# A change to a kernel

A Trainium2 kernel in raw Bass. Each change is traced through the code before it is run; then its result is given, and at the end why.

## The inputs

From the reference program:

~~~python
kernel_name = 'mk_xattn_seq_d1_seqx_r4_342eec'
_drawn_inputs = setup_inputs
def setup_inputs(seed: int=0):
    np.random.seed(seed)
    _w = jnp.asarray
    def _rec_inputs():
        import jax
        import jax.numpy as jnp
        _rk = jax.random.key(seed)
        x = 7.22e-05 + 1 * jax.random.normal(jax.random.fold_in(_rk, 1), (2, 512, 256), jnp.float32)
        _lenS = 512 - jax.random.randint(jax.random.fold_in(_rk, 7), (2,), 0, max(1, 512 // 4) + 1, jnp.int32)
        _lenS2 = 1024 - jax.random.randint(jax.random.fold_in(_rk, 8), (2,), 0, max(1, 1024 // 4) + 1, jnp.int32)
        _ctx_1024P = jax.random.normal(jax.random.fold_in(_rk, 11), (2, 16, 256), jnp.float32)
        _ctx_1024c = jax.random.dirichlet(jax.random.fold_in(_rk, 511), 0.3 * jnp.ones((16,), jnp.float32), (2, 1024))
        _ctx_1024t = jnp.einsum('bsk,bkd->bsd', _ctx_1024c, _ctx_1024P)
        _ctx_1024t = _ctx_1024t * jax.lax.rsqrt(jnp.mean(jnp.square(_ctx_1024t)) + 1e-12) * 0.953939
        ctx_1024 = 4.13588e-05 + 0.999923 * (_ctx_1024t + 0.3 * jax.random.normal(jax.random.fold_in(_rk, 611), (2, 1024, 256), jnp.float32))
        return (x, ctx_1024)
    x, ctx_1024 = _rec_inputs()
    def _L0_xattn_setup():
        import jax, jax.numpy as jnp
        import numpy as np
        N_HEAD, M_DIM, K_DIM, V_DIM = (16, 256, 64, 64)
        LN_EPS = 1e-05
        key = jax.random.key(seed)
        ks = jax.random.split(key, 10)
        B, L = (4, 512)
        q = jax.random.normal(ks[0], (B, L, M_DIM), dtype=jnp.float32)
        k = jax.random.normal(ks[1], (B, L, M_DIM), dtype=jnp.float32)
        v = jax.random.normal(ks[2], (B, L, M_DIM), dtype=jnp.float32)
        s = 1.0 / np.sqrt(M_DIM)
        W_qs = jax.random.normal(ks[3], (M_DIM, N_HEAD * K_DIM), dtype=jnp.float32) * s
        W_ks = jax.random.normal(ks[4], (M_DIM, N_HEAD * K_DIM), dtype=jnp.float32) * s
        W_vs = jax.random.normal(ks[5], (M_DIM, N_HEAD * V_DIM), dtype=jnp.float32) * s
        fc_w = jax.random.normal(ks[6], (N_HEAD * V_DIM, M_DIM), dtype=jnp.float32) * (1.0 / np.sqrt(N_HEAD * V_DIM))
        fc_b = jnp.zeros((M_DIM,), dtype=jnp.float32)
        ln_g = jnp.ones((M_DIM,), dtype=jnp.float32)
        ln_b = jnp.zeros((M_DIM,), dtype=jnp.float32)
        return {'q': q, 'k': k, 'v': v, 'W_qs': W_qs, 'W_ks': W_ks, 'W_vs': W_vs, 'fc_w': fc_w, 'fc_b': fc_b, 'ln_g': ln_g, 'ln_b': ln_b}
    _L0_xattn_all = _L0_xattn_setup()
    _L0_xattn_in = {k: v for k, v in _L0_xattn_all.items() if k in ('W_qs', 'W_ks', 'W_vs', 'fc_w', 'fc_b', 'ln_g', 'ln_b')}
    del _L0_xattn_all
    return {'x': x, 'ctx_1024': ctx_1024, 'L0_xattn_W_qs': _L0_xattn_in['W_qs'], 'L0_xattn_W_ks': _L0_xattn_in['W_ks'], 'L0_xattn_W_vs': _L0_xattn_in['W_vs'], 'L0_xattn_fc_w': _L0_xattn_in['fc_w'], 'L0_xattn_fc_b': _L0_xattn_in['fc_b'], 'L0_xattn_ln_g': _L0_xattn_in['ln_g'], 'L0_xattn_ln_b': _L0_xattn_in['ln_b']}
def setup_inputs(seed=0):
    import zlib
    import numpy as np
    out = dict(_drawn_inputs(seed))
    spreads = {'L0_xattn_fc_b': (0.0, 0.1), 'L0_xattn_ln_g': (1.0, 0.2), 'L0_xattn_ln_b': (0.0, 0.1)}
    factors = {}
    for name, (base, spread) in spreads.items():
        noise = np.random.default_rng([zlib.crc32(name.encode()), seed]).standard_normal(out[name].shape)
        drawn = base * np.exp(spread * noise) if base else spread * noise
        out[name] = jnp.asarray(drawn.astype(out[name].dtype))
    for name, factor in factors.items():
        out[name] = (out[name] * factor).astype(out[name].dtype)
    return out
~~~

## The kernel

This version passes the check below. Parts that the changes do not touch are left out, as marked.

~~~python
import concourse.bass as bass
from concourse import mybir
from contextlib import ExitStack
F32 = mybir.dt.float32
F32R = mybir.dt.float32r
ALU = mybir.AluOpType
ACT = mybir.ActivationFunctionType
AX = mybir.AxisListType
P = 128
B, LQ, LK, D = 2, 512, 1024, 256
HEADS, DH = 16, 64
CC = D // P
PAIRS = HEADS // 2
PHASES = B * PAIRS
QT = LQ // P
KT = LK // P
RUNS = KT // 2
SWEEPS = 2 * QT
FIRST = SWEEPS
EXTRA = 4
BLOCK = 32
GROUPS = PHASES // 2
SCALE = float(DH) ** -0.5
EPS = 1e-5
PRODUCTS = ((0, 0), (0, 1), (1, 0))
TURNS = CC + 2 * CC
PAIR, SINGLE, HEADS = (0, 1), (2,), (3,)
LAST = PHASES - 1
def prepares(n):
    return n + 2 if n + 2 < PHASES else None
def values_of(n):
    return n // 2 + 1 if n // 2 + 1 < GROUPS else None
def turns_second(n):
    return 1 <= n <= TURNS // 2
def sweeps_of(run):
    sweeps = [FIRST + 3 * run + i for i in range(3)] if run < EXTRA else [2 * run + FIRST + EXTRA + i for i in range(2)]
    return [s for s in sweeps if s < SWEEPS * PHASES]
def uses_in_order():
    order = [(("turn", 0, g), (g % 3,)) for g in range(QT)]
    order += [(("q", 0), (1,)), (("turn", 0, 4), (2,)), (("turn", 0, 5), (0,))]
    order += [(("k", 0, 0), HEADS), (("k", 0, 1), (2,))]
    order += [(("v", 0, j), (j % 2,)) for j in range(QT)]
    order += [(("q", 1), (2,)), (("max", 0), (0,)), (("k", 1, 0), (1,))]
    for n in range(PHASES):
        runs = [sweeps_of(RUNS * n + r) for r in range(RUNS)]
        pairs = [[(("sweep", s), PAIR) for s in sweeps] for sweeps in runs]
        order += pairs[0][:2]
        if n == 0:
            order += [(("k", 1, 1), SINGLE)]
        if prepares(n):
            order += [(("q", n + 2), (0,) if n == 0 else SINGLE), (("k", n + 2, 0), (1,) if n == 0 else (0,))]
        if turns_second(n):
            order += [(("turn", 1, 2 * (n - 1)), (1,))]
        if prepares(n):
            order += [(("k", n + 2, 1), SINGLE)]
        order += pairs[0][2:] + pairs[1][:2]
        if n:
            order += [(("den", n - 1), SINGLE)]
        order += pairs[1][2:] + pairs[2][:2]
        if values_of(n):
            order += [(("v", values_of(n), 2 * (n % 2)), SINGLE)]
        if turns_second(n):
            order += [(("turn", 1, 2 * (n - 1) + 1), (0,))]
        if values_of(n):
            order += [(("v", values_of(n), 2 * (n % 2) + 1), (1,))]
        if n >= 2:
            order += [(("out", n - 2, 0), (0,)), (("out", n - 2, 1), SINGLE)]
        order += pairs[2][2:] + pairs[3]
    order += [(("out", LAST - 1, 0), (0,)), (("out", LAST - 1, 1), (1,)), (("den", LAST), SINGLE)]
    return order + [(("out", LAST, t), (t % 2,)) for t in range(QT)]
ORDER = uses_in_order()
PLACE = dict(ORDER)
USE = {key: i for i, key in enumerate(key for key, _ in ORDER if key[0] != "sweep")}
def uses_before():
    holder, before = {}, {}
    for key, banks in ORDER:
        before[key] = sorted({holder[i] for i in banks if i in holder})
        holder.update((i, key) for i in banks)
    return before
BEFORE = uses_before()
def build(nc, x, ctx_in, W_qs, W_ks, W_vs, fc_w, fc_b, ln_g, ln_b, out):
    stack = ExitStack()
    with stack:
        def sb(name, shape, dt=F32):
            return stack.enter_context(nc.sbuf_tensor(name, shape, dt))
        def pb(name, width=512):
            return stack.enter_context(nc.psum_tensor(name, [P, width], F32))
        def sem(name):
            return stack.enter_context(nc.semaphore(name))
# ... lines 90 to 104 left out
        piece = [sb(f"piece{s}", [P, 2, 2, QT]) for s in range(2)]
# ... lines 106 to 120 left out
        ones_r = sb("ones_r", [P, P], F32R)
        stats = sb("stats", [P, B * QT, 6])
        meanvar = sb("meanvar", [P, B * QT, 2])
        rstd = sb("rstd", [P, B * QT])
        st = [pb(f"st{i}", 1024) for i in range(2)]
        heads = pb("heads")
        pair = pb("pair", 1024)
        single = pb("single")
        def st_bank(i, head):
            return st[i][:, head * 512:(head + 1) * 512]
        def bank(key):
            at = PLACE[key]
            if at == HEADS:
                return heads
            return single if at == SINGLE else pair[:, at[0] * 512:(at[-1] + 1) * 512]
        def sweep_banks(s):
            return st[s % 2] if s < FIRST else pair
        x_in = [sem(f"x_in{b}") for b in range(B)]
        ctx_loaded = [sem(f"ctx_loaded{i}") for i in range(2 * B)]
        fcb_in, wqk_in, wv_in, wo_in, gb_in, stored = (
            sem(s) for s in ("fcb_in", "wqk_in", "wv_in", "wo_in", "gb_in", "stored"))
        consts_zero, consts = sem("consts_zero"), sem("consts")
        ones_set = sem("ones_set")
# ... lines 144 to 148 left out
        aux_done = sem("aux_done")
# ... lines 150 to 152 left out
        sweep_done, piece_done = sem("sweep_done"), sem("piece_done")
# ... lines 154 to 158 left out
        heads_done, heads_kept, den_kept = sem("heads_done"), sem("heads_kept"), sem("den_kept")
# ... lines 160 to 163 left out
        var_eps, rstd_done = sem("var_eps"), sem("rstd_done")
        centred, ln_done = sem("centred"), sem("ln_done")
        ADDS = KT - 1
        def summed(c):
            n, kt = divmod(c, KT)
            return (ksum_last, max(kt, 1)) if n == LAST else (ksum_done, ADDS * n + max(kt, 1))
        def emptied(key):
            kind, n = key[0], key[1]
            return {
                "turn": lambda: (turned_lo, TURNS * n + key[2] + 1),
                "q": lambda: (qk_lo, 3 * n + 1),
                "k": lambda: (qk_lo, 3 * n + 2 + key[2]),
                "v": lambda: (v_kept, QT * n + key[2] + 1),
                "den": lambda: (den_kept, n + 1),
                "out": lambda: (y_done, 2 * n + key[2] + 1),
                "max": lambda: (negrow_done, n + 1),
                "sweep": lambda: (piece_done, n + 1),
            }[kind]()
        maxima = [nc.dram_tensor(f"maxima{i}", (BLOCK * P,), F32, kind="Internal").ap() for i in range(2)]
        block = stack.enter_context(nc.Block())
        @block.sync
        def _(eng):
            def load_wqk(n):
                at = n % PAIRS * P
                for i, src in enumerate((W_qs, W_ks)):
                    eng.dma_start(wqk_raw[:, i, :, :], src.rearrange("(c p) n -> p c n", p=P)
                                  [:, :, at:at + P]).then_inc(wqk_in, 16)
            def load_wv(g):
                at = g % (GROUPS // B) * 2 * P
                eng.dma_start(wv_raw[:, :, :], W_vs.rearrange("(c p) n -> p c n", p=P)
                              [:, :, at:at + 2 * P]).then_inc(wv_in, 16)
            def load_wo(n):
                at = n % PAIRS * P
                eng.dma_start(wo_raw[:, :], fc_w[at:at + P, :]).then_inc(wo_in, 16)
            def load_x(b):
                eng.dma_start(y[:, b * QT:(b + 1) * QT, :],
                              x[b].rearrange("(p t) d -> p t d", t=QT)).then_inc(x_in[b], 16)
            def load_ctx(b, half):
                t = half * KT // 2
                eng.dma_start(ctx_raw[:, b * KT + t:b * KT + t + KT // 2, :],
                              ctx_in[b].rearrange("(p t) d -> p t d", t=KT)[:, t:t + KT // 2, :]) \
                    .then_inc(ctx_loaded[2 * b + half], 16)
            def row(tile, src):
                return eng.dma_start(tile[:, :], src.rearrange("(a n) -> a n", a=1).broadcast_to([P, D]))
            def spread_max(n):
                eng.wait_ge(neg_turned, n + 1)
                eng.dma_start(maxima[n % 2].rearrange("(j b q) -> b j q", j=BLOCK, b=P // BLOCK),
                              negmax_turned[n % 2][:, :]).then_inc(max_stored, 16)
                eng.wait_ge(max_stored, 16 * (n + 1))
                eng.dma_start(seed[n % 2][:, :, :].rearrange("p h q -> p (h q)"),
                              maxima[n % 2][0:2 * LQ].rearrange("(a n) -> a n", a=1).broadcast_to([P, 2 * LQ])) \
                    .then_inc(seed_in, 16)
# ... lines 216 to 251 left out
        def _(eng):
# ... lines 253 to 258 left out
            def split_wqk(n):
                eng.wait_ge(wqk_in, 32 * (n + 1))
                hi, lo = wqk[n % 2]
                eng.tensor_copy(hi[:, :, :, :], wqk_raw[:, :, :, :]).then_inc(wqk_hi, 1)
                eng.wait_ge(wqk_hi, n + 1)
                eng.tensor_tensor(lo[:, :, :, :], wqk_raw[:, :, :, :], hi[:, :, :, :].bitcast(F32),
                                  ALU.subtract).then_inc(wqk_split, 1)
            def split_wv(g):
                eng.wait_ge(wv_in, 16 * (g + 1))
                eng.tensor_copy(wv[0][:, :, :], wv_raw[:, :, :]).then_inc(wv_hi, 1)
                eng.wait_ge(wv_hi, g + 1)
                eng.tensor_tensor(wv[1][:, :, :], wv_raw[:, :, :], wv[0][:, :, :].bitcast(F32),
                                  ALU.subtract).then_inc(wv_split, 1)
            def split_wo(n):
                eng.wait_ge(wo_in, 16 * (n + 1))
                eng.tensor_copy(wo[0][:, :], wo_raw[:, :]).then_inc(wo_hi, 1)
                eng.wait_ge(wo_hi, n + 1)
                eng.tensor_tensor(wo[1][:, :], wo_raw[:, :], wo[0][:, :].bitcast(F32),
                                  ALU.subtract).then_inc(wo_split, 1)
            def start_y(b):
                eng.wait_ge(aux_done, USE["turn", b, CC - 1] + 1)
                tiles = y[:, b * QT:(b + 1) * QT, :]
                bias = fcb_row[:, :].rearrange("p (o d) -> p o d", o=1).broadcast_to([P, QT, D])
                eng.tensor_tensor(tiles, tiles, bias, ALU.add).then_inc(y_init, 1)
            def add_chunk(n, kt):
                c = KT * n + kt
                eng.wait_ge(exp_done, c + 1)
                if kt == 1 and n >= 2:
                    eng.wait_ge(aux_done, USE["den", n - 2] + 1)
                if kt > 1:
                    eng.wait_ge(ksum_done, ADDS * n + kt - 1)
                left = probs[(c - 1) % 4] if kt == 1 else ksum[n % 2]
                eng.tensor_tensor(ksum[n % 2][:, :, :], left[:, :, :], probs[c % 4][:, :, :],
                                  ALU.add).then_inc(ksum_done, 1)
            def normalise(n):
                eng.wait_ge(heads_kept, n + 1)
                eng.wait_ge(recip_done, QT * (n + 1))
                eng.tensor_tensor(o_norm[:, :], o_raw[:, :], den[:, :], ALU.mult).then_inc(norm_done, 1)
            def heads_lo(n):
                eng.wait_ge(o_hi, n + 1)
                eng.tensor_tensor(o_part[1][:, :], o_norm[:, :], o_part[0][:, :].bitcast(F32),
                                  ALU.subtract).then_inc(o_lo, 1)
            def deviation(t):
                eng.wait_ge(var_done, t + 1)
                eng.tensor_tensor(rstd[:, t:t + 1], meanvar[:, t, 1:2], eps[:, :], ALU.add).then_inc(var_eps, 1)
                eng.wait_ge(var_eps, t + 1)
                eng.tensor_tensor(rstd[:, t:t + 1], rstd[:, t:t + 1], power[:, :], ALU.pow).then_inc(rstd_done, 1)
            def normalise_last(t):
                tokens = slice(t * P, (t + 1) * P)
                eng.wait_ge(heads_kept, PHASES)
                eng.wait_ge(recip_done, QT * LAST + t + 1)
                eng.tensor_tensor(o_norm[:, tokens], o_raw[:, tokens], den[:, tokens],
                                  ALU.mult).then_inc(norm_done, 1)
            def heads_lo_last(t):
                tokens = slice(t * P, (t + 1) * P)
                eng.wait_ge(o_hi, LAST + t + 1)
                eng.tensor_tensor(o_part[1][:, tokens], o_norm[:, tokens], o_part[0][:, tokens].bitcast(F32),
                                  ALU.subtract).then_inc(o_lo, 1)
# ... lines 317 to 325 left out
            start_y(0)
            eng.wait_ge(aux_done, USE["k", 0, 1] + 1)
            split_wqk(2)
            for n in range(PHASES):
                if n >= 2:
                    normalise(n - 2)
                if n % 2 == 0 and n // 2 + 1 < GROUPS:
                    eng.wait_ge(aux_done, USE["v", n // 2, QT - 1] + 1)
                    split_wv(n // 2 + 1)
                if n < LAST:
                    add_chunk(n, 1)
                if n + 3 < PHASES:
                    eng.wait_ge(aux_done, USE["k", n + 1, 1] + 1)
                    split_wqk(n + 3)
                if n < LAST:
                    add_chunk(n, 2)
                    add_chunk(n, 3)
                if n >= 2:
                    heads_lo(n - 2)
                    if n >= 3:
                        eng.wait_ge(aux_done, USE["out", n - 3, 1] + 1)
                    split_wo(n - 2)
                if n == 2:
# ... lines 349 to 355 left out
            heads_lo(LAST - 1)
            eng.wait_ge(aux_done, USE["out", LAST - 2, 1] + 1)
            split_wo(LAST - 1)
            eng.wait_ge(aux_done, USE["out", LAST - 1, 1] + 1)
            split_wo(LAST)
            for t in range(QT):
# ... lines 362 to 364 left out
            heads_lo_last(QT - 1)
            for t in range(QT, B * QT):
                deviation(t)
        @block.tensor
        def _(eng):
            def take(key):
                for other in BEFORE[key]:
                    eng.wait_ge(*emptied(other))
                return bank(key)
            def turn(b, g):
                to = take(("turn", b, g))
                if g < CC:
                    src, tile0, c = y, b * QT, g
                    eng.wait_ge(x_in[b], 16)
                else:
                    half, c = divmod(g - CC, CC)
                    src, tile0 = ctx_raw, b * KT + half * KT // 2
                    eng.wait_ge(ctx_loaded[2 * b + half], 16)
                for i in range(4):
                    last = nc.tensor.transpose(to[:, i * P:(i + 1) * P], src[:, tile0 + i, c * P:(c + 1) * P],
                                               ident[:, :])
                last.then_inc(aux_done, 1)
            def project(key, which, acts, at):
                to = take(key)
                n = key[1]
                for i, (a, b) in enumerate(PRODUCTS):
                    for c in range(CC):
                        last = nc.tensor.matmul(to[:, :], wqk[n % 2][a][:, which, c, :], acts[b][:, c, at:at + 512],
                                                start=(i == 0 and c == 0),
                                                stop=(i == len(PRODUCTS) - 1 and c == CC - 1))
                last.then_inc(aux_done, 1)
            def project_q(n):
                eng.wait_ge(wqk_split, n + 1)
                eng.wait_ge(turned_lo, TURNS * (n // PAIRS) + CC)
                project(("q", n), 0, xT, n // PAIRS * LQ)
            def project_k(n, half):
                eng.wait_ge(turned_lo, TURNS * (n // PAIRS) + CC + CC * (half + 1))
                project(("k", n, half), 1, cT, n // PAIRS * LK + half * 512)
            def project_v(g, j):
                to = take(("v", g, j))
                b = g // (GROUPS // B)
                if j == 0:
                    eng.wait_ge(turned_lo, TURNS * (b + 1))
                    eng.wait_ge(wv_split, g + 1)
                for t in range(2):
                    at = b * LK + (2 * j + t) * P
                    for i, (wp, ap) in enumerate(PRODUCTS):
                        for c in range(CC):
                            last = nc.tensor.matmul(to[:, t * 2 * P:(t + 1) * 2 * P], cT[ap][:, c, at:at + P],
                                                    wv[wp][:, c, :], start=(i == 0 and c == 0),
                                                    stop=(i == len(PRODUCTS) - 1 and c == CC - 1))
                last.then_inc(aux_done, 1)
            def sweep(s):
                n, i = divmod(s, SWEEPS)
                if n >= PHASES:
                    return
                half, qt = divmod(i, QT)
                if qt == 0:
                    eng.wait_ge(qk_hi, 3 * n + 2 + half)
                if s >= FIRST:
                    take(("sweep", s))
                elif s >= 2:
                    eng.wait_ge(piece_done, s - 1)
                qh, kh = q[n % 3][0], k[n % 3][0]
                to = sweep_banks(s)
                for head in range(2):
                    rows = slice(head * DH, (head + 1) * DH)
                    last = nc.tensor.matmul(to[:, head * 512:(head + 1) * 512], qh[rows, qt * P:(qt + 1) * P],
                                            kh[rows, half * 512:(half + 1) * 512], start=True, stop=True)
                last.then_inc(sweep_done, 1)
            def max_rows(n):
                to = take(("max", n))
                eng.wait_ge(wide_done, n + 1)
                nc.tensor.transpose(to[:, 0:P], negmax_wide[:, :], ident[:, :]).then_inc(aux_done, 1)
            def begin_scores(c):
                eng.wait_ge(piece_done, FIRST)
                eng.wait_ge(ones_set, 2)
                eng.wait_ge(negrow_done, 1)
                for head in range(2):
                    rows = slice(head * DH, (head + 1) * DH)
                    nc.tensor.matmul(st_bank(c, head), ones_r[rows, :],
                                     negrow[rows, :, :].rearrange("p t c -> p (t c)"),
                                     start=True, stop=False, skip_group_check=True)
            def scores(c):
# ... lines 449 to 457 left out
                for left, right in ((kh, qh), (kl, qh), (kh, ql)):
                    for head in range(2):
                        rows = slice(head * DH, (head + 1) * DH)
                        last = nc.tensor.matmul(st_bank(c % 2, head), left[rows, keys], right[rows, :],
                                                start=False, stop=left is kh and right is ql, skip_group_check=True)
                last.then_inc(st_done, 1)
            def times_v(c):
                n, kt = divmod(c, KT)
                if kt == 0:
                    eng.wait_ge(v_kept, QT * (n // 2 + 1))
                    if n:
                        eng.wait_ge(heads_kept, n)
                eng.wait_ge(exp_done, c + 1)
                for head in range(2):
                    at = n % 2 * P + head * DH
                    last = nc.tensor.matmul(heads[head * DH:(head + 1) * DH, :], v[n // 2 % 2][:, kt, at:at + DH],
                                            probs[c % 4][:, head, :], start=(kt == 0), stop=(kt == KT - 1))
                if kt == KT - 1:
                    last.then_inc(heads_done, 1)
            def denominators(n):
                to = take(("den", n))
                eng.wait_ge(*summed(KT * n + KT - 1))
                for head in range(2):
                    last = nc.tensor.matmul(to[head * DH:(head + 1) * DH, :], ones[:, :], ksum[n % 2][:, head, :],
                                            start=True, stop=True)
                last.then_inc(aux_done, 1)
            def project_out_last(t):
                to = take(("out", LAST, t))
                if t == 0:
                    eng.wait_ge(wo_split, PHASES)
                eng.wait_ge(o_lo, LAST + t + 1)
                for i, (a, b) in enumerate(PRODUCTS):
                    last = nc.tensor.matmul(to[:, 0:D], o_part[a][:, t * P:(t + 1) * P], wo[b][:, :],
                                            start=(i == 0), stop=(i == len(PRODUCTS) - 1))
                last.then_inc(aux_done, 1)
            def project_out(n, half):
                to = take(("out", n, half))
                if half == 0:
                    eng.wait_ge(o_lo, n + 1)
                    eng.wait_ge(wo_split, n + 1)
                for t in range(2):
                    tokens = slice((2 * half + t) * P, (2 * half + t + 1) * P)
                    for i, (a, b) in enumerate(PRODUCTS):
                        last = nc.tensor.matmul(to[:, t * D:(t + 1) * D], o_part[a][:, tokens], wo[b][:, :],
                                                start=(i == 0), stop=(i == len(PRODUCTS) - 1))
                last.then_inc(aux_done, 1)
            eng.wait_ge(consts, 1)
            for g in range(QT):
# ... lines 506 to 518 left out
            def run(n, r):
                c = KT * n + 2 * r
                sweeps = sweeps_of(RUNS * n + r)
                for s in sweeps[:1]:
                    sweep(s)
                scores(c)
                scores(c + 1)
                for s in sweeps[1:2]:
                    sweep(s)
            for n in range(PHASES):
                run(n, 0)
                if n == 0:
                    project_k(1, 1)
                if prepares(n):
                    project_q(n + 2)
                    project_k(n + 2, 0)
                if turns_second(n):
                    turn(1, 2 * (n - 1))
                if prepares(n):
                    project_k(n + 2, 1)
                for s in sweeps_of(RUNS * n)[2:]:
                    sweep(s)
                run(n, 1)
                for kt in range(4):
                    times_v(KT * n + kt)
                if n:
# ... lines 545 to 547 left out
                run(n, 2)
                if values_of(n):
                    project_v(values_of(n), 2 * (n % 2))
                if turns_second(n):
                    turn(1, 2 * (n - 1) + 1)
                if values_of(n):
                    project_v(values_of(n), 2 * (n % 2) + 1)
                if n >= 2:
                    project_out(n - 2, 0)
                    project_out(n - 2, 1)
                for s in sweeps_of(RUNS * n + 2)[2:]:
                    sweep(s)
                run(n, 3)
                for kt in range(4, KT):
                    times_v(KT * n + kt)
                for s in sweeps_of(RUNS * n + 3)[2:]:
# ... lines 564 to 570 left out
        def _(eng):
            def turn_hi(b, g):
                key = ("turn", b, g)
                eng.wait_ge(aux_done, USE[key] + 1)
                if g < CC:
                    to = xT[0][:, g, b * LQ:(b + 1) * LQ]
                else:
                    half, c = divmod(g - CC, CC)
                    to = cT[0][:, c, b * LK + half * 512:b * LK + (half + 1) * 512]
                nc.scalar.activation(to, bank(key)[:, :], ACT.Copy).then_inc(turned_hi, 1)
            def q_hi(n):
                eng.wait_ge(aux_done, USE["q", n] + 1)
                nc.scalar.activation(q[n % 3][0][:, :], bank(("q", n))[:, :], ACT.Copy, scale=SCALE).then_inc(qk_hi, 1)
            def k_hi(n, half):
                key = ("k", n, half)
                eng.wait_ge(aux_done, USE[key] + 1)
                nc.scalar.activation(k[n % 3][0][:, half * 512:(half + 1) * 512], bank(key)[:, :], ACT.Copy) \
                    .then_inc(qk_hi, 1)
            def keep_v(g, j):
                key = ("v", g, j)
                eng.wait_ge(aux_done, USE[key] + 1)
                nc.scalar.activation(v[g % 2][:, 2 * j:2 * j + 2, :],
                                     bank(key)[:, :].rearrange("p (t n) -> p t n", t=2), ACT.Copy).then_inc(v_kept, 1)
            def keep_heads(n):
                eng.wait_ge(heads_done, n + 1)
                if n:
                    eng.wait_ge(norm_done, n)
                nc.scalar.activation(o_raw[:, :], heads[:, :], ACT.Copy).then_inc(heads_kept, 1)
            def keep_denominators(n):
                eng.wait_ge(aux_done, USE["den", n] + 1)
                if n:
                    eng.wait_ge(norm_done, n)
                nc.scalar.activation(den[:, :], bank(("den", n))[:, :], ACT.Copy).then_inc(den_kept, 1)
            def heads_hi(n):
                eng.wait_ge(norm_done, n + 1)
                nc.scalar.activation(o_part[0][:, :], o_norm[:, :], ACT.Copy).then_inc(o_hi, 1)
            def heads_hi_last(t):
                tokens = slice(t * P, (t + 1) * P)
                eng.wait_ge(norm_done, LAST + t + 1)
                nc.scalar.activation(o_part[0][:, tokens], o_norm[:, tokens], ACT.Copy).then_inc(o_hi, 1)
            def exps(c):
                if c >= 4:
                    eng.wait_ge(*summed(c - 4))
                eng.wait_ge(st_done, c + 1)
                nc.scalar.activation(probs[c % 4][:, :, :], st[c % 2][:, :].rearrange("p (h q) -> p h q", h=2),
                                     ACT.Exp).then_inc(exp_done, 1)
            def seed_scores(c):
                n, kt = divmod(c, KT)
                if n >= PHASES:
                    return
                if kt == 0 or c == 2:
                    eng.wait_ge(seed_in, 16 * (n + 1))
                eng.wait_ge(exp_done, c - 1)
                nc.scalar.activation(st[c % 2][:, :].rearrange("p (h q) -> p h q", h=2), seed[n % 2][:, :, :],
                                     ACT.Copy).then_inc(seeded, 1)
# ... lines 626 to 639 left out
            for n in range(PHASES):
# ... lines 641 to 643 left out
                if n:
                    keep_heads(n - 1)
                if n == 0:
                    k_hi(1, 1)
                if prepares(n):
                    q_hi(n + 2)
                if n:
                    seed_scores(c + 2)
                if prepares(n):
                    k_hi(n + 2, 0)
                if turns_second(n):
                    turn_hi(1, 2 * (n - 1))
                if n:
                    seed_scores(c + 3)
                if prepares(n):
                    k_hi(n + 2, 1)
                if n == 0:
                    seed_scores(2)
# ... lines 662 to 666 left out
                if n >= 2:
                    heads_hi(n - 2)
                if n:
                    keep_denominators(n - 1)
                exps(c + 4)
                exps(c + 5)
                if values_of(n):
                    keep_v(values_of(n), 2 * (n % 2))
                seed_scores(c + 6)
                if turns_second(n):
                    turn_hi(1, 2 * (n - 1) + 1)
                if values_of(n):
                    keep_v(values_of(n), 2 * (n % 2) + 1)
                seed_scores(c + 7)
                exps(c + 6)
                exps(c + 7)
                seed_scores(c + 8)
                seed_scores(c + 9)
            keep_heads(LAST)
            heads_hi(LAST - 1)
# ... lines 687 to 689 left out
        def _(eng):
            nc.vector.memset(ones[:, :], 1.0).then_inc(ones_set, 1)
            nc.vector.memset(negmax_wide[:, :], 0.0).then_inc(neg_zero, 1)
            nc.vector.memset(negmax[:, :].bitcast(F32), 0.0).then_inc(neg_zero, 1)
            nc.vector.memset(ones_r[:, :].bitcast(F32), 1.0).then_inc(ones_set, 1)
            def turn_lo(b, g):
                key = ("turn", b, g)
                if g < CC:
                    hi, lo = (part[:, g, b * LQ:(b + 1) * LQ] for part in xT)
                else:
                    half, c = divmod(g - CC, CC)
                    hi, lo = (part[:, c, b * LK + half * 512:b * LK + (half + 1) * 512] for part in cT)
                eng.wait_ge(turned_hi, TURNS * b + g + 1)
                nc.vector.tensor_tensor(lo, bank(key)[:, :], hi.bitcast(F32), ALU.subtract).then_inc(turned_lo, 1)
            def q_lo(n):
                eng.wait_ge(qk_hi, 3 * n + 1)
                hi, lo = q[n % 3]
                nc.vector.scalar_tensor_tensor(lo[:, :], bank(("q", n))[:, :], SCALE, hi[:, :].bitcast(F32),
                                               ALU.mult, ALU.subtract).then_inc(qk_lo, 1)
            def k_lo(n, half):
                eng.wait_ge(qk_hi, 3 * n + 2 + half)
                hi, lo = (part[:, half * 512:(half + 1) * 512] for part in k[n % 3])
                nc.vector.tensor_tensor(lo, bank(("k", n, half))[:, :], hi.bitcast(F32), ALU.subtract) \
                    .then_inc(qk_lo, 1)
            def pieces(s):
                n, i = divmod(s, SWEEPS)
                if n >= PHASES:
                    return
                half, qt = divmod(i, QT)
                eng.wait_ge(sweep_done, s + 1)
                nc.vector.tensor_reduce(piece[n % 2][:, half, :, qt], sweep_banks(s)[:, :].rearrange("p (h k) -> p h k", h=2),
                                        AX.X, ALU.max, negate=True).then_inc(piece_done, 1)
            def join_max(n):
                eng.wait_ge(piece_done, SWEEPS * (n + 1))
                if n == 0:
                    eng.wait_ge(neg_zero, 2)
                else:
                    eng.wait_ge(neg_turned, n)
                nc.vector.tensor_reduce(negmax[:, 0:2 * QT].rearrange("p (h c) -> p h c", h=2),
                                        piece[n % 2][:, :, :, :].rearrange("p f h t -> p h t f"),
                                        AX.X, ALU.min).then_inc(neg_done, 1)
            def turn_max(n):
                eng.wait_ge(neg_done, n + 1)
                if n >= 2:
                    eng.wait_ge(max_stored, 16 * (n - 1))
                nc.vector.transpose(negmax_turned[n % 2][:, :], negmax[:, :].bitcast(F32)).then_inc(neg_turned, 1)
            def widen_max():
                nc.vector.tensor_copy(negmax_wide[:, :].rearrange("p (h c) -> p h c", h=2)[:, :, 0:QT],
                                      negmax[:, 0:2 * QT].bitcast(F32).rearrange("p (h c) -> p h c", h=2)) \
                    .then_inc(wide_done, 1)
            def mask_max(n):
                eng.wait_ge(aux_done, USE["max", n] + 1)
                eng.wait_ge(consts, 2)
                rows = bank(("max", n))[:, 0:P].rearrange("p (o c) -> p o c", o=1).broadcast_to([P, QT, P])
                nc.vector.tensor_tensor(negrow[:, :, :], rows, mask[:, :, :], ALU.mult).then_inc(negrow_done, 1)
            def reciprocals(n, t):
                part = den[:, t * P:(t + 1) * P]
                eng.wait_ge(den_kept, n + 1)
                nc.vector.reciprocal(part, part).then_inc(recip_done, 1)
            def reciprocals_last(t):
                tokens = slice(t * P, (t + 1) * P)
                eng.wait_ge(aux_done, USE["den", LAST] + 1)
                if t == 0:
                    eng.wait_ge(norm_done, LAST)
                nc.vector.reciprocal(den[:, tokens], bank(("den", LAST))[:, tokens]).then_inc(recip_done, 1)
            def add_chunk(n, kt):
                c = KT * n + kt
                eng.wait_ge(exp_done, c + 1)
                if kt == 1:
                    eng.wait_ge(aux_done, USE["den", n - 2] + 1)
                if kt > 1:
                    eng.wait_ge(ksum_last, kt - 1)
                left = probs[(c - 1) % 4] if kt == 1 else ksum[n % 2]
                nc.vector.tensor_tensor(ksum[n % 2][:, :, :], left[:, :, :], probs[c % 4][:, :, :],
                                        ALU.add).then_inc(ksum_last, 1)
            def add_y(n, half):
                key = ("out", n, half)
                b = n // PAIRS
                eng.wait_ge(aux_done, USE[key] + 1)
                if n % PAIRS == 0:
                    eng.wait_ge(y_init, b + 1)
                else:
                    eng.wait_ge(y_done, 2 * (n - 1) + half + 1)
                tiles = y[:, b * QT + 2 * half:b * QT + 2 * half + 2, :]
                nc.vector.tensor_tensor(tiles, bank(key)[:, :].rearrange("p (t d) -> p t d", d=D), tiles,
                                        ALU.add).then_inc(y_done, 1)
            def add_y_last(t):
                key = ("out", LAST, t)
                eng.wait_ge(aux_done, USE[key] + 1)
                eng.wait_ge(y_done, 2 * (LAST - 1) + t // 2 + 1)
                tile = y[:, QT + t, :]
                nc.vector.tensor_tensor(tile, bank(key)[:, 0:D], tile, ALU.add).then_inc(y_done, 1)
            def row_statistics(t):
                nc.vector.bn_stats(stats[:, t, :], y[:, t, :]).then_inc(stats_done, 1)
            def row_moments(t):
                eng.wait_ge(stats_done, t + 1)
                nc.vector.bn_aggr(meanvar[:, t, :], stats[:, t, :]).then_inc(var_done, 1)
            def centre(t):
                if t == 0:
                    eng.wait_ge(gb_in, 32)
                eng.wait_ge(var_done, t + 1)
                nc.vector.scalar_tensor_tensor(y[:, t, :], y[:, t, :], meanvar[:, t, 0:1], g_row[:, :],
                                               ALU.subtract, ALU.mult).then_inc(centred, 1)
            def scale_rows(t):
                eng.wait_ge(rstd_done, t + 1)
                eng.wait_ge(centred, t + 1)
                nc.vector.scalar_tensor_tensor(y[:, t, :], y[:, t, :], rstd[:, t:t + 1], b_row[:, :],
                                               ALU.mult, ALU.add).then_inc(ln_done, 1)
# ... lines 798 to 812 left out
            for n in range(PHASES):
                s = [sweeps_of(RUNS * n + r) for r in range(RUNS)]
                def adds(first, count):
                    if n == LAST:
                        for kt in range(first, first + count):
                            add_chunk(n, kt)
                for i in s[0][:2]:
                    pieces(i)
                adds(1, 1)
                if n == 0:
                    k_lo(1, 1)
                if prepares(n):
                    q_lo(n + 2)
                    k_lo(n + 2, 0)
                if turns_second(n):
                    turn_lo(1, 2 * (n - 1))
                for i in s[0][2:] + s[1][:2]:
                    pieces(i)
                adds(2, 2)
                if prepares(n):
                    k_lo(n + 2, 1)
                if PAIRS + 2 <= n < PAIRS + 2 + QT:
                    row_statistics(n - PAIRS - 2)
                    row_moments(n - PAIRS - 2)
                if PAIRS + 3 <= n < PAIRS + 3 + QT:
                    centre(n - PAIRS - 3)
                    scale_rows(n - PAIRS - 3)
# ... lines 840 to 850 left out
                    reciprocals(n - 1, 1)
                adds(5, 1)
                if turns_second(n):
                    turn_lo(1, 2 * (n - 1) + 1)
                if n >= 2:
                    add_y(n - 2, 0)
                if n == LAST:
                    reciprocals(n - 1, 2)
                    reciprocals(n - 1, 3)
                for i in s[2][2:] + s[3]:
                    pieces(i)
                adds(6, 2)
                if n >= 2:
                    add_y(n - 2, 1)
                if 0 < n < LAST:
                    reciprocals(n - 1, 2)
                    reciprocals(n - 1, 3)
            add_y(LAST - 1, 0)
            add_y(LAST - 1, 1)
            reciprocals_last(0)
# ... lines 871 to 882 left out
_INS = ['x', 'ctx_1024', 'L0_xattn_W_qs', 'L0_xattn_W_ks', 'L0_xattn_W_vs', 'L0_xattn_fc_w', 'L0_xattn_fc_b',
        'L0_xattn_ln_g', 'L0_xattn_ln_b']
def kernel(**inputs):
# ... lines 886 to 891 left out
    for name in _INS:
        a = _np.ascontiguousarray(inputs[name])
        arrays[f"in_{name}"] = a
        args.append(nc.dram_tensor(f"in_{name}", a.shape, _mybir.dt.from_np(a.dtype), kind="ExternalInput").ap())
    args.append(nc.dram_tensor("out_0", (B, LQ, D), _mybir.dt.float32, kind="ExternalOutput").ap())
# ... lines 897 to 900 left out
~~~

## The check

Each version is built for the chip and then run in the instruction-level simulator with its race detector on. The run must end, and the outputs must be finite and agree with the reference within bounds. A version can fail by a data race, a semaphore race, a deadlock, NaN or inf, wrong values, a read of memory that it has not written, or a refusal by the build. The simulator fills memory that was never written with NaN and refuses most reads of bytes that still belong to an earlier tile.

## Change 1, to the kernel above

~~~diff
--- before.py
+++ after.py
@@ -24,7 +24,7 @@
 EPS = 1e-5
 PRODUCTS = ((0, 0), (0, 1), (1, 0))
 TURNS = CC + 2 * CC
-PAIR, SINGLE, HEADS = (0, 1), (2,), (3,)
+LEFT, RIGHT, SINGLE, HEADS = (1, 0), (1, 2), (2,), (3,)
 LAST = PHASES - 1
 def prepares(n):
     return n + 2 if n + 2 < PHASES else None
@@ -43,28 +43,30 @@
     order += [(("q", 1), (2,)), (("max", 0), (0,)), (("k", 1, 0), (1,))]
     for n in range(PHASES):
         runs = [sweeps_of(RUNS * n + r) for r in range(RUNS)]
-        pairs = [[(("sweep", s), PAIR) for s in sweeps] for sweeps in runs]
+        pairs = [[(("sweep", s), RIGHT if i == 1 else LEFT) for i, s in enumerate(sweeps)] for sweeps in runs]
         order += pairs[0][:2]
         if n == 0:
-            order += [(("k", 1, 1), SINGLE)]
+            order += [(("k", 1, 1), (0,))]
         if prepares(n):
-            order += [(("q", n + 2), (0,) if n == 0 else SINGLE), (("k", n + 2, 0), (1,) if n == 0 else (0,))]
+            order += [(("q", n + 2), SINGLE if n == 0 else (0,))]
         if turns_second(n):
             order += [(("turn", 1, 2 * (n - 1)), (1,))]
         if prepares(n):
-            order += [(("k", n + 2, 1), SINGLE)]
+            order += [(("k", n + 2, 0), (0,) if n == 0 else SINGLE), (("k", n + 2, 1), HEADS)]
         order += pairs[0][2:] + pairs[1][:2]
         if n:
             order += [(("den", n - 1), SINGLE)]
         order += pairs[1][2:] + pairs[2][:2]
         if values_of(n):
-            order += [(("v", values_of(n), 2 * (n % 2)), SINGLE)]
+            order += [(("v", values_of(n), 2 * (n % 2)), (0,))]
         if turns_second(n):
-            order += [(("turn", 1, 2 * (n - 1) + 1), (0,))]
+            order += [(("turn", 1, 2 * (n - 1) + 1), SINGLE)]
+        if n >= 2:
+            order += [(("out", n - 2, 0), (0,))]
         if values_of(n):
             order += [(("v", values_of(n), 2 * (n % 2) + 1), (1,))]
         if n >= 2:
-            order += [(("out", n - 2, 0), (0,)), (("out", n - 2, 1), SINGLE)]
+            order += [(("out", n - 2, 1), SINGLE)]
         order += pairs[2][2:] + pairs[3]
     order += [(("out", LAST - 1, 0), (0,)), (("out", LAST - 1, 1), (1,)), (("den", LAST), SINGLE)]
     return order + [(("out", LAST, t), (t % 2,)) for t in range(QT)]
@@ -75,7 +77,7 @@
     holder, before = {}, {}
     for key, banks in ORDER:
         before[key] = sorted({holder[i] for i in banks if i in holder})
-        holder.update((i, key) for i in banks)
+        holder.update((i, (key, at)) for at, i in enumerate(banks))
     return before
 BEFORE = uses_before()
 def build(nc, x, ctx_in, W_qs, W_ks, W_vs, fc_w, fc_b, ln_g, ln_b, out):
@@ -124,17 +126,19 @@
         rstd = sb("rstd", [P, B * QT])
         st = [pb(f"st{i}", 1024) for i in range(2)]
         heads = pb("heads")
-        pair = pb("pair", 1024)
-        single = pb("single")
+        aux = pb("aux", 3 * 512)
         def st_bank(i, head):
             return st[i][:, head * 512:(head + 1) * 512]
         def bank(key):
             at = PLACE[key]
             if at == HEADS:
                 return heads
-            return single if at == SINGLE else pair[:, at[0] * 512:(at[-1] + 1) * 512]
-        def sweep_banks(s):
-            return st[s % 2] if s < FIRST else pair
+            return aux[:, at[0] * 512:(at[0] + 1) * 512]
+        def sweep_bank(s, head):
+            if s < FIRST:
+                return st_bank(s % 2, head)
+            at = PLACE["sweep", s][head]
+            return aux[:, at * 512:(at + 1) * 512]
         x_in = [sem(f"x_in{b}") for b in range(B)]
         ctx_loaded = [sem(f"ctx_loaded{i}") for i in range(2 * B)]
         fcb_in, wqk_in, wv_in, wo_in, gb_in, stored = (
@@ -167,7 +171,7 @@
         def summed(c):
             n, kt = divmod(c, KT)
             return (ksum_last, max(kt, 1)) if n == LAST else (ksum_done, ADDS * n + max(kt, 1))
-        def emptied(key):
+        def emptied(key, at=0):
             kind, n = key[0], key[1]
             return {
                 "turn": lambda: (turned_lo, TURNS * n + key[2] + 1),
@@ -177,7 +181,7 @@
                 "den": lambda: (den_kept, n + 1),
                 "out": lambda: (y_done, 2 * n + key[2] + 1),
                 "max": lambda: (negrow_done, n + 1),
-                "sweep": lambda: (piece_done, n + 1),
+                "sweep": lambda: (piece_done, 2 * n + 1 + at),
             }[kind]()
         maxima = [nc.dram_tensor(f"maxima{i}", (BLOCK * P,), F32, kind="Internal").ap() for i in range(2)]
         block = stack.enter_context(nc.Block())
@@ -368,8 +372,8 @@
         @block.tensor
         def _(eng):
             def take(key):
-                for other in BEFORE[key]:
-                    eng.wait_ge(*emptied(other))
+                for other, at in BEFORE[key]:
+                    eng.wait_ge(*emptied(other, at))
                 return bank(key)
             def turn(b, g):
                 to = take(("turn", b, g))
@@ -400,20 +404,22 @@
             def project_k(n, half):
                 eng.wait_ge(turned_lo, TURNS * (n // PAIRS) + CC + CC * (half + 1))
                 project(("k", n, half), 1, cT, n // PAIRS * LK + half * 512)
-            def project_v(g, j):
-                to = take(("v", g, j))
+            def project_v(g, j, tiles=(0, 1)):
+                key = ("v", g, j)
+                to = take(key) if 0 in tiles else bank(key)
                 b = g // (GROUPS // B)
                 if j == 0:
                     eng.wait_ge(turned_lo, TURNS * (b + 1))
                     eng.wait_ge(wv_split, g + 1)
-                for t in range(2):
+                for t in tiles:
                     at = b * LK + (2 * j + t) * P
                     for i, (wp, ap) in enumerate(PRODUCTS):
                         for c in range(CC):
                             last = nc.tensor.matmul(to[:, t * 2 * P:(t + 1) * 2 * P], cT[ap][:, c, at:at + P],
                                                     wv[wp][:, c, :], start=(i == 0 and c == 0),
                                                     stop=(i == len(PRODUCTS) - 1 and c == CC - 1))
-                last.then_inc(aux_done, 1)
+                if 1 in tiles:
+                    last.then_inc(aux_done, 1)
             def sweep(s):
                 n, i = divmod(s, SWEEPS)
                 if n >= PHASES:
@@ -424,12 +430,11 @@
                 if s >= FIRST:
                     take(("sweep", s))
                 elif s >= 2:
-                    eng.wait_ge(piece_done, s - 1)
+                    eng.wait_ge(piece_done, 2 * (s - 1))
                 qh, kh = q[n % 3][0], k[n % 3][0]
-                to = sweep_banks(s)
                 for head in range(2):
                     rows = slice(head * DH, (head + 1) * DH)
-                    last = nc.tensor.matmul(to[:, head * 512:(head + 1) * 512], qh[rows, qt * P:(qt + 1) * P],
+                    last = nc.tensor.matmul(sweep_bank(s, head), qh[rows, qt * P:(qt + 1) * P],
                                             kh[rows, half * 512:(half + 1) * 512], start=True, stop=True)
                 last.then_inc(sweep_done, 1)
             def max_rows(n):
@@ -437,7 +442,7 @@
                 eng.wait_ge(wide_done, n + 1)
                 nc.tensor.transpose(to[:, 0:P], negmax_wide[:, :], ident[:, :]).then_inc(aux_done, 1)
             def begin_scores(c):
-                eng.wait_ge(piece_done, FIRST)
+                eng.wait_ge(piece_done, 2 * FIRST)
                 eng.wait_ge(ones_set, 2)
                 eng.wait_ge(negrow_done, 1)
                 for head in range(2):
@@ -465,7 +470,9 @@
                 n, kt = divmod(c, KT)
                 if kt == 0:
                     eng.wait_ge(v_kept, QT * (n // 2 + 1))
-                    if n:
+                    if prepares(n):
+                        eng.wait_ge(*emptied(("k", n + 2, 1)))
+                    else:
                         eng.wait_ge(heads_kept, n)
                 eng.wait_ge(exp_done, c + 1)
                 for head in range(2):
@@ -531,10 +538,12 @@
                     project_k(1, 1)
                 if prepares(n):
                     project_q(n + 2)
-                    project_k(n + 2, 0)
                 if turns_second(n):
                     turn(1, 2 * (n - 1))
                 if prepares(n):
+                    project_k(n + 2, 0)
+                    if n:
+                        eng.wait_ge(heads_kept, n)
                     project_k(n + 2, 1)
                 for s in sweeps_of(RUNS * n)[2:]:
                     sweep(s)
@@ -551,9 +560,12 @@
                 if turns_second(n):
                     turn(1, 2 * (n - 1) + 1)
                 if values_of(n):
-                    project_v(values_of(n), 2 * (n % 2) + 1)
+                    project_v(values_of(n), 2 * (n % 2) + 1, (0,))
                 if n >= 2:
                     project_out(n - 2, 0)
+                if values_of(n):
+                    project_v(values_of(n), 2 * (n % 2) + 1, (1,))
+                if n >= 2:
                     project_out(n - 2, 1)
                 for s in sweeps_of(RUNS * n + 2)[2:]:
                     sweep(s)
@@ -647,12 +659,12 @@
                     k_hi(1, 1)
                 if prepares(n):
                     q_hi(n + 2)
+                if turns_second(n):
+                    turn_hi(1, 2 * (n - 1))
                 if n:
                     seed_scores(c + 2)
                 if prepares(n):
                     k_hi(n + 2, 0)
-                if turns_second(n):
-                    turn_hi(1, 2 * (n - 1))
                 if n:
                     seed_scores(c + 3)
                 if prepares(n):
@@ -670,14 +682,14 @@
                     keep_denominators(n - 1)
                 exps(c + 4)
                 exps(c + 5)
+                seed_scores(c + 6)
                 if values_of(n):
                     keep_v(values_of(n), 2 * (n % 2))
-                seed_scores(c + 6)
                 if turns_second(n):
                     turn_hi(1, 2 * (n - 1) + 1)
+                seed_scores(c + 7)
                 if values_of(n):
                     keep_v(values_of(n), 2 * (n % 2) + 1)
-                seed_scores(c + 7)
                 exps(c + 6)
                 exps(c + 7)
                 seed_scores(c + 8)
@@ -717,10 +729,19 @@
                     return
                 half, qt = divmod(i, QT)
                 eng.wait_ge(sweep_done, s + 1)
-                nc.vector.tensor_reduce(piece[n % 2][:, half, :, qt], sweep_banks(s)[:, :].rearrange("p (h k) -> p h k", h=2),
-                                        AX.X, ALU.max, negate=True).then_inc(piece_done, 1)
+                if s < FIRST:
+                    both = st[s % 2][:, :].rearrange("p (h k) -> p h k", h=2)
+                elif PLACE["sweep", s] == RIGHT:
+                    both = aux[:, 512:3 * 512].rearrange("p (h k) -> p h k", h=2)
+                else:
+                    for head in range(2):
+                        nc.vector.tensor_reduce(piece[n % 2][:, half, head:head + 1, qt], sweep_bank(s, head),
+                                                AX.X, ALU.max, negate=True).then_inc(piece_done, 1)
+                    return
+                nc.vector.tensor_reduce(piece[n % 2][:, half, :, qt], both, AX.X, ALU.max, negate=True) \
+                    .then_inc(piece_done, 2)
             def join_max(n):
-                eng.wait_ge(piece_done, SWEEPS * (n + 1))
+                eng.wait_ge(piece_done, 2 * SWEEPS * (n + 1))
                 if n == 0:
                     eng.wait_ge(neg_zero, 2)
                 else:
@@ -823,14 +844,17 @@
                     k_lo(1, 1)
                 if prepares(n):
                     q_lo(n + 2)
-                    k_lo(n + 2, 0)
                 if turns_second(n):
                     turn_lo(1, 2 * (n - 1))
-                for i in s[0][2:] + s[1][:2]:
+                if prepares(n):
+                    k_lo(n + 2, 0)
+                for i in s[0][2:] + s[1][:1]:
+                    pieces(i)
+                if prepares(n):
+                    k_lo(n + 2, 1)
+                for i in s[1][1:2]:
                     pieces(i)
                 adds(2, 2)
-                if prepares(n):
-                    k_lo(n + 2, 1)
                 if PAIRS + 2 <= n < PAIRS + 2 + QT:
                     row_statistics(n - PAIRS - 2)
                     row_moments(n - PAIRS - 2)
@@ -854,14 +878,13 @@
                     turn_lo(1, 2 * (n - 1) + 1)
                 if n >= 2:
                     add_y(n - 2, 0)
+                    add_y(n - 2, 1)
                 if n == LAST:
                     reciprocals(n - 1, 2)
                     reciprocals(n - 1, 3)
                 for i in s[2][2:] + s[3]:
                     pieces(i)
                 adds(6, 2)
-                if n >= 2:
-                    add_y(n - 2, 1)
                 if 0 < n < LAST:
                     reciprocals(n - 1, 2)
                     reciprocals(n - 1, 3)
~~~

### Trace

1. Hunks in order.
 - `PAIR` gives way to `LEFT=(1,0)`, `RIGHT=(1,2)`.
 - `uses_in_order`: new banks. `k(n+2,1)` goes to `HEADS`, and `out(n-2,0)` now precedes the second `v`.
 - `uses_before` records `(key, at)`.
 - `pair` + `single` become `aux` of three banks; `sweep_bank(s, head)`.
 - `emptied`: sweep value `2*n+1+at`; `take` unpacks pairs.
 - `project_v` can be cut into tiles 0 and 1.
 - `sweep`, `begin_scores`, `join_max`: `piece_done` thresholds doubled.
 - `times_v`: waits `qk_lo` when `prepares(n)`.
 - Tensor loop: `project_k(n+2,0)` after the turn, a `heads_kept` wait, split `project_v`.
 - Scalar: `turn_hi`, seeds and `keep_v` reordered.
 - Vector `pieces`: one reduce adding 2, or two reduces adding 1 each.
 - Vector loop: `k_lo` and `add_y` moved.

2. PSUM space. `st` takes 4 banks, `heads` 1, `aux` 3*2 KiB = 3 banks, 8 in all, as before with `pair` 2 + `single` 1. `aux` columns 512..1535 are banks 1 and 2, adjacent, so the RIGHT view `(h k)`, h=2 gives head 0 = bank 1 and head 1 = bank 2. That equals `PLACE[..][head]` for (1,2). LEFT puts head 0 in bank 1 and head 1 in bank 0, and `sweep_bank` addresses it the same way.

3. Does `piece_done` count right? Each sweep adds 2 in all. Sweep s starts from 2s; after LEFT head 0 the value is 2s+1, after head 1 it is 2s+2. `emptied` gives 2s+1 for at=0 and 2s+2 for at=1, and `enumerate(banks)` makes at the head index. For RIGHT both values are met by the single +2. `s<FIRST`: s=2 waits 2 (sweep 0 read), s=7 waits 12 (sweeps 0..5 read). `begin_scores` waits 16, `join_max(0)` 16, `join_max(15)` 256: all of phase n. Only the vector queue increments it, strict FIFO, so no other increment can meet a wait.

4. Is `.then_inc(piece_done, 2)` legal on a compute instruction? The Trainium skill's overview (Key Constraints) says compute semaphores increment by 1. It does not say what a builder does with 2. No printed line refuses it. This stays a residual risk of refusal.

5. Do issue order and `USE` agree? ORDER without sweeps in phase n: [k(1,1)], q, turn, k0, k1, den, v first, turn, out0, v second, out1. The tensor loop: `project_q`, `turn`, `project_k(..,0)`, `project_k(..,1)`, then den (partly left out), `project_v` first, `turn`, `project_v(..,(0,))` with no increment, `project_out(..,0)` +1, `project_v(..,(1,))` +1, `project_out(..,1)` +1. This matches. With n=0 or 1 there is no out, and the halves run back to back. In n=14, 15 there is no v.

6. Bank handovers, n=0. Sweep 8 LEFT follows k(1,0) in bank 1 (`qk_lo` 5) and max in bank 0 (`negrow_done` 1). Sweep 9 RIGHT waits sweep 8 at 0 (17) and q(1) in bank 2 (`qk_lo` 4). k(1,1) in bank 0 waits sweep 8 at 1 (18). q(2) in bank 2 waits sweep 9 at 1 (20). k(2,0) in bank 0 waits `qk_lo` 6. Vector issues pieces 8, 9, `k_lo(1,1)`, `q_lo(2)`, `k_lo(2,0)`, pieces 10, 11, `k_lo(2,1)`, 12. Sweep 10 LEFT waits k(2,0), `qk_lo` 8, and sweep 9. Each is produced by something already issued.

7. Middle, n=6. Sweeps 60 LEFT, 61 RIGHT; q(8) in bank 0 waits 60 at 1; k(8,0) in bank 2 waits 61 at 1; 62 LEFT waits 61 at 0 and q(8); 63 RIGHT waits 62 at 0 and k(8,0); den(5) in bank 2 waits 63 at 1; 64 LEFT; 65 RIGHT waits den(5), `den_kept` 6. That last is a new dependence: is `keep_denominators(5)` held behind anything later on tensor? It stands before `exps(c+4)`, and needs `norm_done` 5, from gpsimd at n=6's phase or earlier. No cycle. v(4,0) in bank 0 waits 64 at 1; out(4,0) in bank 0 waits `v_kept`; v(4,1) in bank 1 waits 65 at 0; out(4,1) in bank 2 waits 65 at 1; 66 LEFT waits v(4,1) and out(4,0); 67 RIGHT waits out(4,1), `y_done` 10. Vector now runs `add_y(4,1)` before pieces 66 and 67, which this needs.

8. Last phases. n=14 has 124..127 only, n=15 none. out(13,0) waits out(12,0); out(13,1) waits den(14); out(14,1) in bank 1 waits sweep 127 at 0 (255); den(15) waits out(13,1). At n=15 vector runs `adds(5,1)`, then both `add_y(13,·)`, then `adds(6,2)`; `adds(6,2)` waits only `exp_done`, and scalar's `exps(c+6)` needs `ksum_last` 2, long given. It closes.

9. `heads` is shared. `keep_heads(n-1)` reads it, tensor waits `heads_kept` n before `project_k(n+2,1)`, and `k_hi`, `k_lo` read it. `times_v(KT*n)` waits `qk_lo` 3n+9, which is met only by `k_lo(n+2,1)`, itself after `k_hi`. For n=14, 15 it waits `heads_kept`. n=0: BEFORE gives k(0,0), `qk_lo` 2. No bank conflict. The first `v` product starts with `start=(kt == 0)` per head, whose rows 0-63 and 64-127 are separate quadrants, so old bits do not matter.

10. Does the earlier `heads_kept` wait deadlock? `keep_heads(n-1)` waits `norm_done` n-1, from `normalise(n-2)`, which needs `recip_done` 4(n-1): vector's tail of phase n-1, needing sweeps tensor issued in phase n-1. Nothing of tensor after the wait is needed. Scalar before it has the exps of c and c+1 (partly left out), whose `scores` are in `run(n, 0)`. `k_lo(n+2,1)` stands after `pieces(s[1][0])`; that sweep waits only q(n+2) and older pieces, and tensor issues it before `times_v`.

11. Scalar reorder. `seed_scores(c+6)` waits `exp_done` c+5, after `exps(c+4)`; c+7 waits c+6, after `exps(c+5)`. `keep_v` of the second v now waits for out(n-2,0) through the aux count. That out needs `o_lo` n-1 and `wo_split` n-1. `heads_hi(n-2)` precedes on scalar, and gpsimd's `heads_lo(n-2)` follows `add_chunk(n, 3)`, needing `exp_done` c+4 = `exps(c+3)`, already issued. `split_wo` waits out(n-3,1), phase n-1. No cycle.

12. Split v. Tile 0 takes bank 1 columns 0..255 and finishes with `stop` before out(n-2,0) writes bank 0; tile 1 starts in columns 256..511. By the Trainium skill's PSUM page its `start` clears only bits, and tile 0 accumulates no more. Matmuls complete in program order, so one increment covers both.

13. Shapes and names. A LEFT reduce writes `[P,1]` from `[P,512]`; the index `head:head+1` keeps the axis. `sorted` compares tuples by kind, then integers, and equal kinds have equal lengths. `("sweep", s)` stays in PLACE. The vector `row_statistics(0)` at n=10 reads y after `add_y(7,0)`: ordered through sweep s3[0], whose take waits `y_done` 15, and its pieces; tiles 2, 3 through s3[1] and `y_done` 16.

14. Weighing. Nothing fails in counts, banks or queue order. The riskiest new access is `k(n+2,1)` in `heads`, closed by `eng.wait_ge(heads_kept, n)` and `eng.wait_ge(*emptied(("k", n + 2, 1)))`. The residual doubts are the increment by 2 and the left-out vector lines. The forecast is a pass.

Verdict before the run: it passes the check (chance of passing: 84 in 100).

### Result

The version passed the check. It also gave the right result on a Trainium2 chip.

## Why change 1 passed

A near version deadlocked:

~~~text
DeadlockException: Deadlock detected!
simulate(): machine quiescent with 6 timeline(s) still parked — deadlock:
  Core 0: PE waits for DVE, DVE waits for PE.
  Core 0: PE is stuck at I-1126 (EventSemaphore, just before kernel.py:437): qk_lo (Sem128) is 8 and must be >= 9. DVE I-5017 (TensorTensor, kernel.py:720) would add 1, but comes 2 instructions after I-5014, where DVE is stuck; 39 more instructions would add to it.
  Core 0: DVE is stuck at I-5014 (EventSemaphore, just before kernel.py:737): sweep_done (Sem130) is 12 and must be >= 13. PE I-1128 (Matmult, kernel.py:437) would add 1, but comes 2 instructions after I-1126, where PE is stuck; 115 more instructions would add to it.
[cut]
~~~

From that version to this one (the hunks that bear on the fault; 4 others are left out):

~~~diff
--- before.py
+++ after.py
@@ -47,11 +47,11 @@
         order += pairs[0][:2]
         if n == 0:
-            order += [(("k", 1, 1), (1,))]
+            order += [(("k", 1, 1), (0,))]
         if prepares(n):
-            order += [(("q", n + 2), (0,) if n == 0 else (1,)), (("k", n + 2, 0), (1,) if n == 0 else (0,))]
+            order += [(("q", n + 2), SINGLE if n == 0 else (0,))]
         if turns_second(n):
             order += [(("turn", 1, 2 * (n - 1)), (1,))]
         if prepares(n):
-            order += [(("k", n + 2, 1), SINGLE)]
+            order += [(("k", n + 2, 0), (0,) if n == 0 else SINGLE), (("k", n + 2, 1), HEADS)]
         order += pairs[0][2:] + pairs[1][:2]
         if n:
@@ -471,5 +471,7 @@
                 if kt == 0:
                     eng.wait_ge(v_kept, QT * (n // 2 + 1))
-                    if n:
+                    if prepares(n):
+                        eng.wait_ge(*emptied(("k", n + 2, 1)))
+                    else:
                         eng.wait_ge(heads_kept, n)
                 eng.wait_ge(exp_done, c + 1)
@@ -537,8 +539,10 @@
                 if prepares(n):
                     project_q(n + 2)
-                    project_k(n + 2, 0)
                 if turns_second(n):
                     turn(1, 2 * (n - 1))
                 if prepares(n):
+                    project_k(n + 2, 0)
+                    if n:
+                        eng.wait_ge(heads_kept, n)
                     project_k(n + 2, 1)
                 for s in sweeps_of(RUNS * n)[2:]:
@@ -841,12 +845,15 @@
                 if prepares(n):
                     q_lo(n + 2)
-                    k_lo(n + 2, 0)
                 if turns_second(n):
                     turn_lo(1, 2 * (n - 1))
-                for i in s[0][2:] + s[1][:2]:
+                if prepares(n):
+                    k_lo(n + 2, 0)
+                for i in s[0][2:] + s[1][:1]:
+                    pieces(i)
+                if prepares(n):
+                    k_lo(n + 2, 1)
+                for i in s[1][1:2]:
                     pieces(i)
                 adds(2, 2)
-                if prepares(n):
-                    k_lo(n + 2, 1)
                 if PAIRS + 2 <= n < PAIRS + 2 + QT:
                     row_statistics(n - PAIRS - 2)
~~~

The weak point is the reuse of bank 2 early in each phase. In phase 0, sweep 12 has `RIGHT` banks (1, 2).

In the near version k(2,1) sat in `SINGLE`, which is bank 2. Sweep 12 therefore had to wait for `emptied(("k", 2, 1))`, which is `qk_lo` 3*2+2+1 = 9. The vector loop ran `for i in s[0][2:] + s[1][:2]`, pieces 10, 11 and 12, before `k_lo(2, 1)`. Piece 12 waits `sweep_done` 13. The message shows this cycle: PE at `qk_lo` 8, needing 9, and DVE at `sweep_done` 12, needing 13.

This version puts k(n+2,1) in `HEADS`. Bank 2 before sweep 12 then holds q(2), emptied at `qk_lo` 7 by `q_lo(2)`, which vector issues before piece 10. `k_lo(n + 2, 1)` also stands after `s[1][:1]`, before piece 12.

Sharing `heads` needs two guards. `eng.wait_ge(heads_kept, n)` stands before the projection, and `eng.wait_ge(*emptied(("k", n + 2, 1)))` stands before the first `times_v`. Sweep 12 is issued before that second wait.

The rule comes from the code and the message: a tensor wait for vector work must be met by a vector instruction that does not stand behind a vector wait for work which tensor issues only after that tensor wait.

The trace in hindsight. The forecast was right. Step 6 decided it, with the vector order "pieces 10, 11, `k_lo(2,1)`, 12"; steps 9 and 10 closed the reuse of `heads`.

Step 8 is false in "`adds(6,2)` waits only `exp_done`": `add_chunk` also waits `ksum_last` 5 and 6, both met by earlier vector adds.

Step 10 is false in "that sweep waits only q(n+2) and older pieces". Sweep 11 at n=0 waits sweep 10 alone. For n=1 to 3 the sweep also waits the turn in bank 1, `turned_lo` 7 at n=1, which `turn_lo(1, 0)` gives earlier on vector.

The result settles step 4's doubt: an increment of 2 is accepted and gave the right result on the chip. Steps 5, 10 and 11 rested partly on left-out lines.

To carry over. When PSUM banks are reassigned between sweeps and projections, take each sweep's previous bank holder and, where a vector read empties it, check that this read is queued before the vector read that waits for that sweep.
